# A change to a kernel

A Trainium2 kernel in raw Bass. Each change is traced through the code before it is run; then its result is given, and at the end why.

## The inputs

From the reference program:

~~~python
kernel_name = 'mk_seq_preln_d4_jaxref_r8_d32b67'
~~~

The reference program's inputs, by name, type and shape:

~~~text
L0_attn_hidden_states: float32 [2, 1024, 128]
L0_attn_w_attn: float32 [128, 384]
L0_attn_b_attn: float32 [384]
L0_attn_w_proj: float32 [128, 128]
L0_attn_b_proj: float32 [128]
L0_ffn_w_gate: int32 [384, 128]
L0_ffn_w_up: int32 [384, 128]
L0_ffn_w_down: int32 [128, 384]
L1_attn_Wq: float32 [128, 128]
L1_attn_bq: float32 [128]
L1_attn_Wk: float32 [128, 128]
L1_attn_bk: float32 [128]
L1_attn_Wv: float32 [128, 128]
L1_attn_bv: float32 [128]
L1_ffn_base_W: float32 [128, 128]
L1_ffn_base_b: float32 [128]
L1_ffn_shared_A: float32 [16, 128]
L1_ffn_shared_B: float32 [128, 16]
L1_ffn_routed_A: float32 [6, 16, 128]
L1_ffn_routed_B: float32 [6, 128, 16]
L1_ffn_router_W: float32 [6, 128]
L1_ffn_router_b: float32 [6]
L2_attn_Wq: float32 [128, 128]
L2_attn_bq: float32 [128]
L2_attn_Wk: float32 [128, 128]
L2_attn_bk: float32 [128]
L2_attn_Wv: float32 [128, 128]
L2_attn_bv: float32 [128]
L2_attn_Wo: float32 [128, 128]
L2_attn_bo: float32 [128]
L2_ffn_gate_w: float32 [128, 8]
L2_ffn_w1: float32 [8, 128, 256]
L2_ffn_b1: float32 [8, 256]
L2_ffn_w2: float32 [8, 256, 128]
L2_ffn_b2: float32 [8, 128]
L2_ffn_ln_g: float32 [8, 128]
L2_ffn_ln_b: float32 [8, 128]
L3_attn_W_qkv: float32 [128, 3072]
L3_attn_RF: float32 [16, 64, 64]
L3_attn_W_out: float32 [1024, 128]
L3_attn_b_out: float32 [128]
L3_ffn_gate_w: float32 [8, 128]
L3_ffn_w1: float32 [8, 512, 128]
L3_ffn_w2: float32 [8, 128, 512]
L3_ffn_w3: float32 [8, 512, 128]
~~~

## The kernel

This version passes the check below. Parts that the changes do not touch are left out, as marked.

~~~python
import itertools
from contextlib import ExitStack
import numpy as np
import concourse.bass as bass
from concourse import mybir
F32 = mybir.dt.float32
BF16 = mybir.dt.bfloat16
F32R = mybir.dt.float32r
I32 = mybir.dt.int32
ALU = mybir.AluOpType
ACT = mybir.ActivationFunctionType
AX = mybir.AxisListType
P = 128
B, S, D = 2, 1024, 128
T = B * S
NT = T // P
CH = 512
# ... lines 18 to 25 left out
class Norm:
    def __init__(self, nc, m, k, before, biased, counted):
        self.nc, self.m, self.k, self.before, self.biased, self.counted = nc, m, k, before, biased, counted
        self.early = before.early
        self.banks, self.bias_late = (6, 7), False
        self.split, self.splits_before = None, m.splits
# ... lines 32 to 36 left out
    def split_xnT(self):
        self.split = tuple(self.m.rounded.take(name, [P, T], F32R) for name in ("x_high", "x_low"))
        self.m.splits += 1
        return self.split
# ... lines 41 to 46 left out
    def done(self, c):
# ... lines 48 to 57 left out
    def statistics(self, dve, c):
# ... lines 59 to 62 left out
        for t in range(c * TPC, (c + 1) * TPC):
            last = nc.vector.bn_stats(m.stats[:, t, :], m.x[:, t, :])
        last.then_inc(m.ln_var, 1)
        dve.wait_ge(m.ln_var, 2 * self.value(c) - 1)
        for t in range(c * TPC, (c + 1) * TPC):
            last = nc.vector.bn_aggr(m.meanvar[:, t, :], m.stats[:, t, :])
        last.then_inc(m.ln_var, 1)
    def normalise(self, dve, c):
# ... lines 71 to 73 left out
        for t in range(c * TPC, (c + 1) * TPC):
            last = nc.vector.tensor_scalar(m.xn[:, t, :], m.x[:, t, :], m.meanvar[:, t, 0:1],
                                           m.rstd[:, t:t + 1], ALU.subtract, ALU.mult)
        last.then_inc(m.ln_xn, 1)
    def gpsimd(self, pool, bias):
# ... lines 79 to 87 left out
        for c in range(NC):
            if self.split:
                cs = slice(c * CH, (c + 1) * CH)
                high, low = self.split
                pool.wait_ge(m.x_high_set, self.split_value(c))
                nc.gpsimd.tensor_tensor(low[:, cs], m.xnT[:, cs], high[:, cs].bitcast(F32), ALU.subtract).then_inc(m.x_low_set, 1)
            if bias is not None and not self.bias_late:
                self.add_bias(pool, bias, c)
    def add_bias(self, pool, bias, c):
# ... lines 97 to 101 left out
        nc.gpsimd.tensor_tensor(xs, xs, bias.unsqueeze(1).broadcast_to([P, TPC, D]), ALU.add).then_inc(m.biased, 1)
    def wait_xnT(self, pe, c):
# ... lines 104 to 109 left out
        while self.turned < min(c + 2, NC):
# ... lines 111 to 114 left out
            for j in range(TPC):
                last = nc.tensor.transpose(m.ps[:, self.banks[n % len(self.banks)], j * P:(j + 1) * P], m.xn[:, n * TPC + j, :], m.ident[:, :])
            last.then_inc(m.ln_turned, 1)
            self.turned += 1
        pe.wait_ge(m.ln_xnT, self.value(c))
        if self.split:
            pe.wait_ge(m.x_low_set, self.split_value(c))
    def copy_xnT(self, act, c):
        nc, m = self.nc, self.m
        while self.copied < min(c + 1, NC):
            n = self.copied
            act.wait_ge(m.ln_turned, self.value(n))
            nc.scalar.activation(m.xnT[:, n * CH:(n + 1) * CH], m.ps[:, self.banks[n % len(self.banks)], :], ACT.Copy).then_inc(m.ln_xnT, 1)
            if self.split:
                act.wait_ge(m.ln_xnT, self.value(n))
                nc.scalar.activation(self.split[0][:, n * CH:(n + 1) * CH], m.xnT[:, n * CH:(n + 1) * CH], ACT.Copy).then_inc(m.x_high_set, 1)
            self.copied += 1
def l0_attn(nc, m, A, sem, sb, norm):
    H, HD, PAD, GH = 16, 8, 32, 4
    G = H // GH
    UNITS = B * G
    TB = S // P
    QC = S // CH
    SLOTS_Q, SLOTS_K = (0, 0, 0, 1, 1, 2), (0, 1, 2, 1, 0, 0)
    RUNS = [[(0, 0, 1, 3), (1, 3, 1, 2), (2, 5, 1, 1)], [(0, 0, 1, 1), (0, 4, 1, 2), (1, 1, 2, 2), (2, 2, 1, 1)]]
    STACKED = HD * len(SLOTS_Q)
    HALF = 64
# ... lines 142 to 147 stand in the diff
    bv = sb("l0a_bv", [P, D])
    weight = sb("l0a_weight", [P, S])
    identb = sb("l0a_identb", [P, P], BF16)
    before = sb("l0a_before", [P, 2, P], BF16)
    parts = sb("l0a_parts", [P, 3, 2, 2 * CH], BF16)
    vones = sb("l0a_vones", [P, NT, H, HD + 1])
    qs = sb("l0a_qs", [P, BUFS, 2, S], BF16)
    ks = sb("l0a_ks", [P, BUFS, 2, S], BF16)
    negmax = sb("l0a_negmax", [P, 2, 2, GH, TB])
    nrest = sb("l0a_nrest", [P, GH, TB])
    nparts = sb("l0a_nparts", [P, 2, TB, GH * 3], BF16)
    mrows = sb("l0a_mrows", [GH * 3, 2, S], BF16)
    ring = sb("l0a_ring", [P, RING - 1, GH, CH])
# ... lines 161 to 166 stand in the diff
    parts_out = [sem(f"l0a_parts_out{b}") for b in range(B)]
    w_in, w_all = norm.loads(7)
    v_ones, cleared, tails_in = sem("l0a_v_ones"), sem("l0a_cleared"), sem("l0a_tails_in")
    p_mm, high_set, rest_set, mid_set, low_set = (sem(f"l0a_{n}") for n in ("p_mm", "high_set", "rest_set", "mid_set", "low_set"))
    v_mm, v_set = sem("l0a_v_mm"), sem("l0a_v_set")
# ... lines 172 to 178 stand in the diff
    GROUPS = [(qc, kt) for qc in range(QC) for kt in range(TB - 1, TPC * qc - 1, -1)]
    NG = len(GROUPS)
    LAST = [max(n for n, g in enumerate(GROUPS) if g[0] == qc) for qc in range(QC)]
    PIECES = [(i, pair, j) for i in range(TB) for pair in range(2) for j in range(0, S - i * P, CH)]
    NP = len(PIECES)
    def probs(g):
        i = g % RING
        return m.xnT[:, :].rearrange("p (h n) -> p h n", h=GH) if i == 0 else ring[:, i - 1, :, :]
    def width(n):
        qc, kt = GROUPS[n]
        return min(CH, P * (kt + 1) - CH * qc)
    def piece_width(n):
        i, _, j = PIECES[n]
        return min(CH, S - i * P - j)
    HALVES = 2 * NG
    def window(u):
        return (0, HALVES - 10) if u == 1 else ((u - 1) * HALVES - 10, (u - 1) * HALVES + HALVES - 10)
    def pieces_at():
        at = {}
        for u in range(1, UNITS):
            first, end = window(u)
            span = [2 * width(h // 2 % NG) + 300 for h in range(first, end)]
            cost = [2 * piece_width(n) + 150 for n in range(NP)]
            n = spent = gone = 0
            for h, t in zip(range(first, end), span):
                gone += t
                while n < NP and (spent + cost[n] / 2) * sum(span) <= gone * sum(cost):
                    at.setdefault(h, []).append((u, n))
                    spent += cost[n]
                    n += 1
            assert n == NP
# ... lines 210 to 227 stand in the diff
    def schedule():
        yield from (("max", 0, n) for n in range(NP))
        yield from ((what, 0, 0) for what in ("split", "turn_max", "take_max"))
        due = {}
        for u in range(UNITS):
            for n in range(NG):
# ... lines 234 to 240 stand in the diff
                    for what, late in (("take_num", 1), ("turn_num", 3), ("divide", 4)):
                        due.setdefault(at + 2 * LAG + late, []).append((what, u, LAST.index(n)))
            if u:
                for what, late in (("split", 0), ("turn_max", 1), ("take_max", 2)):
                    due.setdefault(window(u)[1] + late, []).append((what, u, 0))
        for at, pieces in PIECES_AT.items():
            due[at][1:1] = [("max", u, n) for u, n in pieces]
        for at in sorted(due):
            yield from due[at]
    def sync(sp):
# ... lines 251 to 253 left out
        sp.dma_start(bv[:, :], A["L0_attn_bv"].broadcast_to([P, D])).then_inc(w_in, 16)
        sp.dma_start(weight[:, :], A["L0_attn_weight"]).then_inc(w_in, 16)
        sp.dma_start(identb[:, :], A["L0_attn_ident"]).then_inc(w_in, 16)
        sp.dma_start(before[:, :, :], A["L0_attn_before"]).then_inc(w_in, 16)
        ones = A["L0_attn_tail"][STACKED:LONG, :].unsqueeze(1).broadcast_to([LONG - STACKED, 2, S])
        for buf in range(BUFS):
            for e in range(2):
                sp.dma_start(ks[HALF * e + STACKED:HALF * e + LONG, buf, :, :], ones).then_inc(tails_in, 16)
        for c in range(NC):
            for j in range(2):
                sp.wait_ge(low_set, 2 * c + j + 1)
                for part, slot, step, n in RUNS[j]:
                    dst = scratch[j, slot:slot + step * (n - 1) + 1:step, :, c * CH:(c + 1) * CH].rearrange("s f t -> f s t")
                    src = parts[:, part, j, c % 2 * CH:(c % 2 + 1) * CH].unsqueeze(1).broadcast_to([P, n, CH])
                    sp.dma_start(dst, src).then_inc(parts_out[c // QC], 16)
            if c == QC - 1:
                for u in range(BUFS):
# ... lines 271 to 276 left out
    def maxima(sp, u):
        sp.wait_ge(mrows_set, u + 1)
        for h in range(GH):
            rows = qs[HALF * (h % 2) + STACKED:HALF * (h % 2) + LONG, u % BUFS, h // 2, :]
            sp.dma_start(rows, mrows[3 * h:3 * h + 3, u % 2, :]).then_inc(mrows_in[u % BUFS], 16)
    def stack(sp, u):
        b, g = divmod(u, G)
        sp.wait_ge(parts_out[b], OUT)
        if u >= BUFS:
            sp.wait_ge(s_mm, 2 * HALVES * (u - BUFS + 1))
        for j, to in enumerate((qs, ks)):
            src = scratch[j].rearrange("s (r h) t -> (s r) h t", h=H)
            for e in range(2):
                first = g * GH + e
# ... lines 291 to 313 stand in the diff
            norm.wait_xnT(pe, c)
            for j in range(2):
                n = 2 * c + j
                if n >= 4:
                    pe.wait_ge(rest_set, n - 3)
                nc.tensor.matmul(m.ps[:, n % 4, :], w[:, j, :], m.xnT[:, c * CH:(c + 1) * CH], start=True, stop=True).then_inc(p_mm, 1)
            if c:
                pe.wait_ge(v_set, c)
            for t in range(c * TPC, (c + 1) * TPC):
                mm = nc.tensor.matmul(m.ps[:, 4, t % TPC * P:(t % TPC + 1) * P], m.xnT[:, t * P:(t + 1) * P], w[:, 2, :], start=True, stop=True)
# ... lines 324 to 326 left out
        pe.wait_ge(tails_in, 16 * 2 * BUFS)
        def scores_by_query(u, n):
            i, pair, j = PIECES[n]
            k = u * NP + n
            if n == 0:
                pe.wait_ge(stack_in[u % BUFS], STACK * (u // BUFS + 1))
# ... lines 333 to 335 left out
            wd = piece_width(n)
            for e in range(2):
                rows = slice(HALF * e, HALF * e + STACKED)
                mm = nc.tensor.matmul(m.ps[:, bank + e, 0:wd], qs[rows, u % BUFS, pair, i * P:(i + 1) * P],
                                      ks[rows, u % BUFS, pair, i * P + j:i * P + j + wd], start=True, stop=(j > 0), skip_group_check=True)
            if j == 0:
                for e in range(2):
                    mm = nc.tensor.matmul(m.ps[:, bank + e, 0:P], identb[:, :], before[:, 0, :], start=False, stop=True, skip_group_check=True)
            mm.then_inc(a_mm, 1)
        in_bank7 = {"num": 0, "max": 0}
        def turn_maxima(u, _):
# ... lines 347 to 349 left out
            in_bank7["max"] += 1
            for i in range(TB):
                mm = nc.tensor.transpose(m.ps7b[0:GH * 3, i * P:(i + 1) * P], nparts[:, u % 2, i, :], identb[:, :])
            mm.then_inc(n_turned, 1)
        def scores_by_key(u, at):
            n, p = at
            qc, kt = GROUPS[n]
            h = u * HALVES + 2 * n + p
            if n == 0 and p == 0:
# ... lines 359 to 380 stand in the diff
                else:
                    pe.wait_ge(cleared, 1)
            for h in range(GH):
                mm = nc.tensor.matmul(m.ps[PAD * h:PAD * h + HD + 1, 6, 0:wd], vones[:, b * TB + kt, u % G * GH + h, :],
                                      probs(u * NG + n)[:, h, 0:wd], start=(kt == TB - 1), stop=(n == LAST[qc]), skip_group_check=True)
            mm.then_inc(pv_mm, 1)
        def turn_numerators(u, qc):
            k = u * QC + qc
            pe.wait_ge(num_out, k + 1)
# ... lines 390 to 393 left out
            for j in range(TPC):
                mm = nc.tensor.transpose(m.ps[:, 7, j * P:(j + 1) * P], numT[:, k % 2, j * P:(j + 1) * P], m.ident[:, :])
            mm.then_inc(num_turned, 1)
        do = {"max": scores_by_query, "turn_max": turn_maxima, "exp": scores_by_key, "times_v": times_v, "turn_num": turn_numerators}
        for what, u, n in schedule():
            if what in do:
                do[what](u, n)
        pe.wait_ge(max_set, NP * UNITS)
        for c in range(NC):
            pe.wait_ge(o_set, min(UNITS * QC, (c // QC + 1) * G * QC))
            for j in range(TPC):
                mm = nc.tensor.transpose(m.ps[:, c, j * P:(j + 1) * P], o[:, c * TPC + j, :], m.ident[:, :])
# ... lines 406 to 411 left out
    def scalar(act):
        def high(n):
# ... lines 414 to 418 left out
            nc.scalar.activation(parts[:, 0, n % 2, cs], m.ps[:, n % 4, :], ACT.Identity, bias=bqk[:, n % 2:n % 2 + 1]).then_inc(high_set, 1)
        def mid(n):
            cs = slice(n // 2 % 2 * CH, (n // 2 % 2 + 1) * CH)
            act.wait_ge(rest_set, n + 1)
            nc.scalar.activation(parts[:, 1, n % 2, cs], rest[:, n % 2, :], ACT.Copy).then_inc(mid_set, 1)
        high(0)
        for n in range(2 * NC):
            if n + 1 < 2 * NC and n + 1 != 2 * QC:
                high(n + 1)
# ... lines 428 to 433 stand in the diff
            wd = width(n)
            if g >= RING:
                act.wait_ge(pv_mm, g - RING + 1)
            for e in range(2):
                act.wait_ge(s_mm, 2 * (2 * g + p) + e + 1)
                nc.scalar.activation(probs(g)[:, 2 * p + e, 0:wd], m.ps[:, 4 + e, 0:wd], ACT.Exp, scale=SCALE).then_inc(exps, 1)
        def take_numerators(u, qc):
            k = u * QC + qc
            act.wait_ge(pv_mm, u * NG + LAST[qc] + 1)
            if k >= 2:
                act.wait_ge(num_turned, k - 1)
            nc.scalar.activation(numT[:, k % 2, :], m.ps[:, 6, :], ACT.Copy).then_inc(num_out, 1)
        def take_maxima(u, _):
            act.wait_ge(n_turned, u + 1)
            nc.scalar.activation(mrows[:, u % 2, :], m.ps7b[0:GH * 3, :], ACT.Copy).then_inc(mrows_set, 1)
        do = {"exp": exp, "take_num": take_numerators, "take_max": take_maxima}
        for what, u, n in schedule():
            if what in do:
                do[what](u, n)
        for c in range(NC):
# ... lines 454 to 456 left out
            nc.scalar.activation(oT, m.ps[:, c, :], ACT.Copy).then_inc(oT_set, 1)
    def vector(dve, after):
        def left_of_high(n):
# ... lines 460 to 464 left out
            nc.vector.scalar_tensor_tensor(out=rest[:, n % 2, :], in0=m.ps[:, n % 4, :], scalar=bqk[:, n % 2:n % 2 + 1],
                                           in1=parts[:, 0, n % 2, cs], op0=ALU.add, op1=ALU.subtract).then_inc(rest_set, 1)
        left_of_high(0)
        for n in range(2 * NC):
# ... lines 469 to 472 left out
            if n % 2:
                dve.wait_ge(v_mm, c + 1)
                dve.wait_ge(v_ones, 1)
                nc.vector.tensor_tensor(vones[:, c * TPC:(c + 1) * TPC, :, 0:HD], m.ps[:, 4, :].rearrange("p (t h e) -> p t h e", h=H, e=HD),
                                        bv[:, :].rearrange("p (h e) -> p h e", e=HD).unsqueeze(1).broadcast_to([P, TPC, H, HD]), ALU.add).then_inc(v_set, 1)
            dve.wait_ge(mid_set, n + 1)
            nc.vector.tensor_tensor(parts[:, 2, n % 2, cs], rest[:, n % 2, :], parts[:, 1, n % 2, cs], ALU.subtract).then_inc(low_set, 1)
# ... lines 480 to 483 left out
        def maximum(u, n):
# ... lines 485 to 488 left out
            nc.vector.tensor_reduce(negmax[:, u % 2, j // CH, 2 * pair:2 * pair + 2, i], m.ps[:, bank:bank + 2, 0:piece_width(n)], AX.X, ALU.max,
                                    negate=True).then_inc(max_set, 1)
        def split_maxima(u, _):
# ... lines 492 to 501 left out
            nc.vector.tensor_tensor(nrest[:, :, :], mine, part(0), ALU.subtract).then_inc(nsplit, 1)
            dve.wait_ge(nsplit, 4 * u + 3)
            nc.vector.tensor_copy(part(1), nrest[:, :, :]).then_inc(nsplit, 1)
            dve.wait_ge(nsplit, 4 * u + 4)
            nc.vector.tensor_tensor(part(2), nrest[:, :, :], part(1), ALU.subtract).then_inc(nparts_set, 1)
        def divide(u, qc):
            k = u * QC + qc
            b, g = divmod(u, G)
            dve.wait_ge(num_turned, k + 1)
            turned = m.ps[:, 7, :].rearrange("p (t h e) -> p t h e", h=GH, e=PAD)
            r = rec[:, k % 2, :].rearrange("p (t h) -> p t h", h=GH)
            nc.vector.reciprocal(r, turned[:, :, :, HD]).then_inc(rec_set, 1)
            dve.wait_ge(rec_set, k + 1)
# ... lines 515 to 525 stand in the diff
        for c in range(NC):
            dve.wait_ge(y_mm, c + 1)
            dve.wait_ge(m.biased, norm.biased_value(c))
            xs = m.x[:, c * TPC:(c + 1) * TPC, :]
            nc.vector.tensor_tensor(xs, m.ps[:, c, :].rearrange("p (j d) -> p j d", d=D), xs, ALU.add).then_inc(x_done, 1)
            after(dve, c)
    return Part([(x_done, norm.done(c)) for c in range(NC)], tensor=tensor, vector=vector, scalar=scalar, gpsimd=gpsimd, sync=sync,
                before_norm={"gpsimd": set_ones}, bias="L0_attn_b_proj")
def l0_ffn(nc, m, A, sem, sb, norm):
    F = 384
    FT = F // P
    SCALE = 1.0 / 127.0
# ... lines 538 to 548 left out
    def dequantise(dve):
        dve.wait_ge(w_in, w_all)
        nc.vector.tensor_scalar(w[:, :, :], wi[:, :, :], SCALE, None, ALU.mult).then_inc(w_scaled, 1)
    def tensor(pe):
# ... lines 553 to 561 left out
        def down(c):
            if c >= 2:
                pe.wait_ge(x_done, norm.done(c - 2))
            for f in range(FT):
                pe.wait_ge(h_done, c * FT + f + 1)
                for j in range(TPC):
                    mm = nc.tensor.matmul(m.ps[:, 4 + c % 2, j * P:(j + 1) * P], hT[:, c % 2, f, j * P:(j + 1) * P],
                                          w[:, 2, f * P:(f + 1) * P], start=(f == 0 and j == 0), stop=(f == FT - 1), skip_group_check=True)
# ... lines 570 to 596 left out
    return Part([(x_done, norm.done(c)) for c in range(NC)], tensor=tensor, vector=vector, scalar=scalar, sync=sync,
                before_norm={"vector": dequantise})
def l1_attn(nc, m, A, sem, sb, norm):
    H, HD = 16, 8
    HB = NT // 2
    SCALE = HD ** -0.5
# ... lines 603 to 618 left out
    step, exps, x_done = sem("l1a_step"), sem("l1a_exps"), sem("l1a_x_done")
    ORDER = [t for half in range(2) for pos in range(2) for t in range(pos * HB + half * TPC, pos * HB + half * TPC + TPC)]
    def sync(sp):
# ... lines 622 to 626 left out
        sp.dma_start(bias[:, 0, :], A["L1_attn_bkv"][0:1, :].broadcast_to([P, D])).then_inc(w_in, 16)
        sp.dma_start(bias[:, 1, :], A["L1_attn_bkv"][1:2, :].broadcast_to([P, D])).then_inc(w_in, 16)
        sp.dma_start(bias[:, 4, :], A["L1_attn_bkv"][1:2, :].broadcast_to([P, D])).then_inc(w_in, 16)
    def widen(dve):
        dve.wait_ge(w_in, w_all)
        for j in range(2):
            ins = nc.vector.tensor_copy(bwide[:, j, :], bcol[:, j:j + 1].broadcast_to([P, P]))
# ... lines 634 to 641 left out
    def take_rotated(act):
        act.wait_ge(rot_mm, 1)
        nc.scalar.activation(w[:, 2:4, :].rearrange("p a b -> p (a b)"), m.ps[:, 0, 0:2 * P], ACT.Copy)
        nc.scalar.activation(bias[:, 2:4, :].rearrange("p a b -> p (a b)"), m.ps[:, 0, 2 * P:4 * P], ACT.Copy).then_inc(rot_set, 1)
    def tensor(pe):
        pe.wait_ge(rot_set, 1)
        for n, t in enumerate(ORDER):
# ... lines 649 to 652 left out
            width = 2 * D if t < HB else 3 * D
            nc.tensor.matmul(m.ps[:, n % 4, 0:width], m.xnT[:, t * P:(t + 1) * P], cols, start=True, stop=True).then_inc(mm_done, 1)
    def scalar(act):
        norm.copy_xnT(act, NC - 1)
        for half in range(2):
            act.wait_ge(step, STEPS * half + 4)
            nc.scalar.activation(ex[:, :, :], sc[:, :, :], ACT.Exp, scale=SCALE).then_inc(exps, 1)
    STEPS = 11
    def vector(dve, after):
# ... lines 662 to 671 left out
        for half in range(2):
# ... lines 673 to 683 left out
            then(nc.vector.tensor_tensor(sc[:, :, :], sc[:, :, :], mx[:, :].unsqueeze(1).broadcast_to([P, 2, TPC * H]), ALU.subtract))
# ... lines 685 to 688 left out
            dve.wait_ge(exps, half + 1)
# ... lines 690 to 692 left out
            weight = lambda j: ex[:, j, :].rearrange("p (t h) -> p t h", h=H).unsqueeze(3).broadcast_to([P, TPC, H, HD])
            split = lambda a: a.rearrange("p t (h e) -> p t h e", e=HD)
# ... lines 695 to 704 left out
def l1_ffn(nc, m, A, sem, sb, norm):
# ... lines 706 to 720 left out
    h_mm, step, exps = sem("l1f_h_mm"), sem("l1f_step"), sem("l1f_exps")
    h_set, turned, hT_set = sem("l1f_h_set"), sem("l1f_turned"), sem("l1f_hT_set")
    y_mm, x_done = sem("l1f_y_mm"), m.x_done
    def sync(sp):
        for dst, name in ((wa, "L1_ffn_wa"), (wb, "L1_ffn_wb"), (base, "L1_ffn_base")):
            sp.dma_start(dst[:, :], A[name]).then_inc(w_in, 16)
        sp.dma_start(rb[:, :], A["L1_ffn_rb"].broadcast_to([P, E])).then_inc(w_in, 16)
    def tensor(pe):
# ... lines 729 to 736 left out
        for c in range(NC + 1):
# ... lines 738 to 744 left out
            if c:
                b = c - 1
                pe.wait_ge(hT_set, b + 1)
                if b >= 2:
                    pe.wait_ge(x_done, norm.done(b - 2))
# ... lines 750 to 755 left out
    def scalar(act):
        norm.copy_xnT(act, NC - 1)
        act.wait_ge(step, STEP_D)
        nc.scalar.activation(e_[:, :, :], e_[:, :, :], ACT.Exp).then_inc(exps, 1)
        for c in range(NC):
# ... lines 761 to 763 left out
            nc.scalar.activation(hT[:, c % 2, :], m.ps[0:HID, 4 + c % 2, :], ACT.Copy).then_inc(hT_set, 1)
    STEP_D = 3 + RANK_STEPS
    def vector(dve, after):
# ... lines 767 to 787 left out
        dve.wait_ge(exps, 1)
# ... lines 789 to 811 left out
def l2_attn(nc, m, A, sem, sb, norm):
    H, HD = 16, 8
    G = H // 4
    PAD = 32
# ... lines 816 to 825 left out
    low, expd = (early[:, n * 2 * CH:(n + 1) * 2 * CH].rearrange("p (a b) -> p a b", a=2) for n in range(2))
# ... lines 827 to 831 left out
    at = sb("l2a_at", [P, 2, G, 4 * P])
# ... lines 833 to 842 left out
    qm_set, a_mm, a_set, s_mm, s_set = (sem(f"l2a_{n}") for n in ("qm_set", "a_mm", "a_set", "s_mm", "s_set"))
# ... lines 844 to 846 left out
    def sync(sp):
# ... lines 848 to 850 left out
        sp.dma_start(bv[:, :], A["L2_attn_bv"].broadcast_to([P, D])).then_inc(w_in, 16)
# ... lines 852 to 859 left out
    def gpsimd(pool):
        pool.wait_ge(own_set, 1)
        for t in range(NT):
# ... lines 863 to 866 left out
            nc.gpsimd.tensor_tensor(qm[:, t % 2, :, :], phi[:, 0, t * P:(t + 1) * P].unsqueeze(1).broadcast_to([P, 4, P]),
                                    own[:, :].unsqueeze(2).broadcast_to([P, 4, P]), ALU.mult).then_inc(qm_set, 1)
            if 1 <= t <= NC:
                norm.add_bias(pool, m.bias_of["L2_attn_bo"], t - 1)
    def tensor(pe):
# ... lines 872 to 895 left out
        def scores(t):
            pe.wait_ge(qm_set, t + 1)
            for g in range(G):
                if t:
                    pe.wait_ge(a_set, G * (t - 1) + g + 1)
                rows = slice(PAD * g, PAD * (g + 1))
                nc.tensor.matmul(m.ps[:, g, :], phi[rows, 1, t * P:(t + 1) * P], qm[rows, t % 2, :, :], start=True, stop=True).then_inc(a_mm, 1)
        def add_state(t):
            if t:
                pe.wait_ge(s_set, t)
            nc.tensor.matmul(m.ps[:, 7, 0:H * VW], ktok[:, t, :], vpad[:, t, :, 0:VW], start=(t % TB == 0), stop=True,
                             skip_group_check=True).then_inc(s_mm, 1)
        def numerators(t):
# ... lines 909 to 915 left out
            for g in range(G):
                pe.wait_ge(a_set, G * t + g + 1)
                for j in range(4):
                    mm = nc.tensor.matmul(m.ps[PAD * j:PAD * (j + 1), 4, g * P:(g + 1) * P], vpad[:, t, 4 * g + j, :],
                                          at[:, t % 2, g, j * P:(j + 1) * P], start=(t % TB == 0 and g == 0), stop=(g == G - 1),
                                          skip_group_check=True)
# ... lines 922 to 929 left out
        def project(c):
            pe.wait_ge(o_set, (c + 1) * TPC)
            if c:
                pe.wait_ge(x_done, norm.done(c - 1))
# ... lines 934 to 952 left out
    def scalar(act):
# ... lines 954 to 960 left out
        for c in range(NC):
            act.wait_ge(k_turned, c + 1)
            nc.scalar.activation(ktok[:, c * TPC:(c + 1) * TPC, :].rearrange("p t d -> p (t d)"), m.ps[:, 5, :], ACT.Copy).then_inc(ktok_set, 1)
        def oT_copy(c):
            act.wait_ge(o_turned, c + 1)
            nc.scalar.activation(oT[:, :], m.ps[:, 6, :], ACT.Copy).then_inc(oT_set, 1)
        for t in range(NT):
# ... lines 968 to 970 left out
            nc.scalar.activation(numT[:, t % 2, :], m.ps[:, 4, :], ACT.Copy).then_inc(n_out, 1)
# ... lines 972 to 974 left out
    def vector(dve, after):
        def lower(n):
# ... lines 977 to 979 left out
            nc.vector.tensor_scalar(low[:, n % 2, :], m.ps[:, n % 4, :], bqk[:, n % 2:n % 2 + 1], 0.0, ALU.add, ALU.min).then_inc(lowered, 1)
# ... lines 981 to 983 left out
        for n in range(2 * NC):
            if n + 1 < 2 * NC:
                lower(n + 1)
            if n % 2:
# ... lines 988 to 991 left out
                nc.vector.tensor_tensor(vpad[:, ts, :, 0:HD], m.ps[:, 4, :].rearrange("p (t h e) -> p t h e", h=H, e=HD),
                                        bv[:, :].rearrange("p (h e) -> p h e", e=HD).unsqueeze(1).broadcast_to([P, TPC, H, HD]), ALU.add).then_inc(v_set, 1)
# ... lines 994 to 1000 left out
        def mask_scores(t):
            if t >= 2:
                dve.wait_ge(n_mm, t - 1)
            for g in range(G):
                dve.wait_ge(a_mm, G * t + g + 1)
                nc.vector.tensor_tensor(at[:, t % 2, g, :].rearrange("p (j q) -> p j q", q=P), m.ps[:, g, :].rearrange("p (j q) -> p j q", q=P),
                                        causal[:, :].unsqueeze(1).broadcast_to([P, 4, P]), ALU.mult).then_inc(a_set, 1)
        def mask_state(t):
            dve.wait_ge(s_mm, t + 1)
            nc.vector.tensor_tensor(state[:, (t + 1) % 2, :, 0:VW], m.ps[:, 7, 0:H * VW].rearrange("p (h e) -> p h e", e=VW),
                                    hmask[:, :].unsqueeze(2).broadcast_to([P, H, VW]), ALU.mult).then_inc(s_set, 1)
        def divide(t):
# ... lines 1013 to 1018 left out
            nc.vector.tensor_tensor(o[:, t, :].rearrange("p (h e) -> p h e", e=HD), turned[:, :, 0:HD],
                                    rec[:, t % 2, :].unsqueeze(2).broadcast_to([P, H, HD]), ALU.mult).then_inc(o_set, 1)
# ... lines 1021 to 1038 left out
def l2_ffn(nc, m, A, sem, sb, norm):
# ... lines 1040 to 1060 left out
    logits, step, exps = sem("l2f_logits"), sem("l2f_step"), sem("l2f_exps")
# ... lines 1062 to 1067 left out
    def sync(sp):
        sp.dma_start(gate[:, :], A["L2_ffn_gate_w"]).then_inc(small_in, 16)
        sp.dma_start(lnb[:, :], A["L2_ffn_ln_b"]).then_inc(small_in, 16)
        sp.dma_start(b2[:, :, :].rearrange("p e d -> p (e d)"), A["L2_ffn_b2"].broadcast_to([P, E * D])).then_inc(small_in, 16)
        sp.dma_start(lng[:, :, :].rearrange("p e d -> p (e d)"), A["L2_ffn_ln_g"].broadcast_to([P, E * D])).then_inc(small_in, 16)
# ... lines 1073 to 1137 left out
    def scalar(act):
        norm.copy_xnT(act, NC - 1)
        act.wait_ge(step, 2 + RANK_STEPS)
        nc.scalar.activation(gap[:, :], gap[:, :], ACT.Exp).then_inc(exps, 1)
        def turn(c):
            act.wait_ge(turned, c + 1)
            nc.scalar.activation(wteT[:, c * CH:(c + 1) * CH], m.ps[0:E, 6 + c % 2, :], ACT.Copy).then_inc(wteT_set, 1)
# ... lines 1145 to 1165 left out
    def gpsimd(pool):
# ... lines 1167 to 1169 left out
        def add_b2(i, k):
            c = k % NC
            nc.gpsimd.tensor_tensor(xb[:, k % 4, :, :], m.xn[:, c * TPC:(c + 1) * TPC, :],
                                    b2[:, expert(i, k), :].broadcast_to([P, TPC, D]), ALU.add).then_inc(xb_done, 1)
# ... lines 1174 to 1176 left out
        def body(i, k, n, last=False):
# ... lines 1178 to 1193 left out
        last = E // 2 - 1
        for k in range(UNROLL):
            body(last, k, None, last=(k >= UNROLL - 2))
        for k in (UNROLL - 2, UNROLL - 1):
            pool.wait_ge(zn_done, last * UNROLL + (k + 1))
            times_g(last, k)
    def vector(dve, after):
# ... lines 1201 to 1212 left out
        dve.wait_ge(exps, 1)
# ... lines 1214 to 1239 left out
        def shift(i, k, last=False):
# ... lines 1241 to 1280 left out
def l3_attn(nc, m, A, sem, sb, norm):
# ... lines 1282 to 1285 left out
    sb("rounded", [P, ROUNDED])
# ... lines 1287 to 1293 left out
    rows = sb("l3a_rows", [P, 2])
# ... lines 1295 to 1306 left out
    recip, high, rest = (phik[:, n // 2, n % 2 * CH:(n % 2 + 1) * CH] for n in range(3))
# ... lines 1308 to 1313 left out
    s_mm = sem("l3a_s_mm")
# ... lines 1315 to 1324 left out
    N_REC = 7
# ... lines 1326 to 1329 left out
    def sync(sp):
# ... lines 1331 to 1334 left out
        sp.dma_start(rows[:, :], A["L3_attn_rows"]).then_inc(w_in, 16)
# ... lines 1336 to 1342 left out
    def tensor(pe):
# ... lines 1344 to 1357 left out
        def phi_k_xn(n):
# ... lines 1359 to 1365 left out
            if t == TB - 1:
                mm.then_inc(s_mm, 1)
# ... lines 1368 to 1396 left out
        def normaliser(c):
# ... lines 1398 to 1402 left out
            for r in range(RT):
                g = 32 * (r % 4)
                mm = nc.tensor.matmul(m.ps[g:g + 32, 2, :], knorm[:, b, r, :], phiq[:, c % 2, r, :], start=(r < 4), stop=(r >= 4),
                                      skip_group_check=True)
# ... lines 1407 to 1420 left out
        def finish(c):
            pe.wait_ge(n_rec, N_REC * (c + 1))
            pe.wait_ge(tail_act, 2 * (c // (NC // B)) + 2)
            if c:
                pe.wait_ge(x_done, norm.done(c - 1))
# ... lines 1426 to 1448 left out
    def scalar(act):
        for n in range(4):
            act.wait_ge(prod, n + 1)
            nc.scalar.activation(wrf_high[:, 4 * n:4 * n + 4, :].rearrange("p a b -> p (a b)"), m.ps[:, n, :], ACT.Copy).then_inc(prod_high, 1)
    def low_products(dve):
        dve.wait_ge(w_in, w_all)
        nc.vector.tensor_copy(sel[:, :, :], sel_in).then_inc(sel_set, 1)
        for n in range(4):
            dve.wait_ge(prod_high, n + 1)
            flat = lambda a: a[:, 4 * n:4 * n + 4, :].rearrange("p a b -> p (a b)")
            nc.vector.tensor_tensor(flat(wrf_low), m.ps[:, n, :], flat(wrf_high).bitcast(F32), ALU.subtract).then_inc(prod_low, 1)
    def scalar_main(act):
        def s_copy(b):
            act.wait_ge(s_mm, b + 1)
# ... lines 1463 to 1479 left out
        def tail_copy(b, dst, n):
            act.wait_ge(tail_mm, n)
            nc.scalar.activation(dst.rearrange("p (a b) c -> p a (b c)", a=2), m.ps[:, 6:8, :], ACT.Copy).then_inc(tail_act, 1)
# ... lines 1483 to 1494 left out
    def vector(dve, after):
        def knorms(b):
            dve.wait_ge(s_out, b + 1)
            nc.vector.tensor_tensor(knorm[:, b, :, :], kmask[:, :, :], s_sb[:, b, :, D:SW].broadcast_to([P, RT, 32]), ALU.mult).then_inc(knorm_set, 1)
        def mask_kv(b):
            dve.wait_ge(tail_mm, 3 * b + 2)
            nc.vector.tensor_tensor(kv[:, :, :], m.ps[:, 6:8, :].rearrange("p a (b c) -> p (a b) c", c=P),
                                    blocks[:, :].unsqueeze(1).broadcast_to([P, RT, P]), ALU.mult).then_inc(tail_dve, 1)
        def reciprocals(c, step):
            done = N_REC * c
# ... lines 1505 to 1512 left out
            elif step == 5:
                dve.wait_ge(n_rec, done + 4)
                nc.vector.tensor_copy(high.bitcast(F32R), recip).then_inc(n_rec, 1)
                nc.vector.tensor_scalar(rest, recip, rows[:, 1:2], None, ALU.mult).then_inc(n_rec, 1)
            elif step == 6:
                if c >= 2:
                    dve.wait_ge(b_mm, (c - 1) * RT)
                dve.wait_ge(n_rec, done + 6)
                nc.vector.scalar_tensor_tensor(out=rn[:, c % 2, :], in0=high, scalar=rows[:, 0:1], in1=rest, op0=ALU.mult, op1=ALU.add).then_inc(n_rec, 1)
# ... lines 1522 to 1545 left out
def l3_ffn(nc, m, w_dram, gate_dram, sem, sb, sb_late, norm):
# ... lines 1547 to 1566 left out
    PIECES = 4
    SPLIT_AT = {(1, 2): 0, (2, 0): 1, (2, 2): 2, (3, 0): 3}
    exps = sem("l3f_exps")
# ... lines 1570 to 1584 left out
    def tensor(pe):
        pe.wait_ge(gate_in, gate_all)
        for t in range(NT):
            if t % TPC == 0:
                norm.wait_xnT(pe, t // TPC)
            last = nc.tensor.matmul(m.ps[:, 5, t * E:(t + 1) * E], m.xnT[:, t * P:(t + 1) * P], gate[:, :], start=True, stop=True)
        last.then_inc(logits, 1)
# ... lines 1592 to 1607 left out
        def down(i, k):
            u, c = divmod(k, NC)
            pe.wait_ge(y_done, i * (2 * NC) + (k + 1))
            for f in range(FT):
                pe.wait_ge(h_done, i * (2 * NC * FT) + (k * FT + f + 1 + 2))
                for j in range(TPC):
                    last = nc.tensor.matmul(m.ps[:, 4 + k % 2, j * P:(j + 1) * P], hT[:, k % 2, f, j * P:(j + 1) * P],
                                            w[:, u, W2 + f * P:W2 + (f + 1) * P], start=(f == 0 and j == 0),
                                            stop=(f == FT - 1), skip_group_check=True)
            last.then_inc(down_done, 1)
# ... lines 1618 to 1626 left out
    def scalar(act):
        def split_w(u, q):
            nc.scalar.activation(w_high[:, u, columns(q)], w[:, u, columns(q)], ACT.Copy).then_inc(w_high_set, 1)
# ... lines 1630 to 1635 left out
        def routing_exps():
            act.wait_ge(shifted, 1)
            nc.scalar.activation(e1[:, :, :], d1[:, :, :], ACT.Exp, scale=-1.0).then_inc(exps, 1)
            act.wait_ge(shifted, 2)
            nc.scalar.activation(e2[:, :, :], d2[:, :, :], ACT.Exp, scale=-1.0).then_inc(exps, 1)
        def body(i, last, first=False):
# ... lines 1642 to 1656 left out
    def vector(dve, after):
        dve.sem_inc(h_done, 2)
        dve.sem_inc(y_done, 2)
        def low(out, whole, high, done):
            return nc.vector.tensor_tensor(out, whole, high.bitcast(F32), ALU.subtract).then_inc(done, 1)
# ... lines 1662 to 1673 left out
        def distances():
            nc.vector.tensor_tensor(d1[:, :, :], bc(r.first[:, :]), L[:, :, :], ALU.subtract).then_inc(shifted, 1)
# ... lines 1676 to 1684 left out
        def weights():
            dve.wait_ge(exps, 2)
# ... lines 1687 to 1706 left out
        def outputs(i, k):
# ... lines 1708 to 1710 left out
            for j in range(TPC):
                t = c * TPC + j
                last = nc.vector.scalar_tensor_tensor(out=m.x[:, t, :], in0=m.ps[:, 4 + k % 2, j * P:(j + 1) * P],
                                                      scalar=wte[:, t, bass.ds(i * 2 + u, 1)], in1=m.x[:, t, :],
                                                      op0=ALU.mult, op1=ALU.add)
            last.then_inc(y_done, 1)
        def body(i, last, first=False):
# ... lines 1718 to 1770 left out
class Arena:
    def __init__(self, area):
        self.area, self.used = area, 0
    def fresh(self):
        self.used = 0
        return self.take
    def take(self, name, shape, dt=F32):
        size = {F32: 4, F32R: 4, I32: 4, BF16: 2}[dt]
        words = (int(np.prod(shape[1:])) * size + 31) // 32 * 8
        assert self.used + words <= self.area.shape[1], (name, self.used, words)
        flat = self.area[0:shape[0], self.used:self.used + words]
        self.used += words
        flat = (flat if dt in (F32, F32R) else flat.bitcast(dt))[:, 0:int(np.prod(shape[1:]))]
        if len(shape) == 2:
            return flat
        names = "abcd"[:len(shape) - 1]
        return flat.rearrange(f"p ({' '.join(names)}) -> p {' '.join(names)}", **{n: k for n, k in zip(names[1:], shape[2:])})
def program(nc, A, out, parts):
    with ExitStack() as ctx:
        def sb(name, shape, dt=F32):
            return ctx.enter_context(nc.sbuf_tensor(name, shape, dt))
        def sem(name):
            return ctx.enter_context(nc.semaphore(name))
        m = Memory()
        m.ps = ctx.enter_context(nc.psum_tensor("ps", [P, 8, 512], F32))
# ... lines 1796 to 1801 left out
        m.ident = sb("ident", [P, P])
# ... lines 1803 to 1817 left out
        with nc.sbuf_tensor("arena0", [P, ARENAS[0]], F32) as area0:
            arenas[0] = Arena(area0)
        m.rounded = Arena(sb("rounded", [P, ROUNDED], F32R))
# ... lines 1821 to 1845 left out
        last = built[-1][1]
# ... lines 1847 to 1851 left out
        def _(sp):
# ... lines 1853 to 1855 left out
            sp.dma_start(m.ident[:, :], A["ident"]).then_inc(m.consts_in, 16)
            sp.dma_start(m.descending[:, :], A["descending"]).then_inc(m.consts_in, 16)
            for n, name in enumerate(BIASES):
                m_bias = m.bias[:, n, :]
                sp.dma_start(m_bias, A[name].broadcast_to([P, D])).then_inc(m.consts_in, 16)
# ... lines 1861 to 1867 left out
            for c in range(NC):
                sp.wait_ge(*last.ready[c])
# ... lines 1870 to 1872 left out
        def _(pe):
# ... lines 1874 to 1879 left out
        def _(dve):
# ... lines 1881 to 1886 left out
        def _(act):
# ... lines 1888 to 1892 left out
        def _(pool):
# ... lines 1894 to 1902 left out
def layouts(a):
# ... lines 1904 to 1923 left out
    before = np.where(np.tril(np.ones((P, P)), -1) > 0, -1e30, 0)
# ... lines 1925 to 1972 left out
    rows = np.zeros((4, 32, 2), np.float32)
# ... lines 1974 to 1991 left out
~~~

## The check

Each version is built for the chip and then run in the instruction-level simulator with its race detector on. The run must end, and the outputs must be finite and agree with the reference within bounds. A version can fail by a data race, a semaphore race, a deadlock, NaN or inf, wrong values, a read of memory that it has not written, or a refusal by the build. The simulator fills memory that was never written with NaN and refuses most reads of bytes that still belong to an earlier tile.

## Change 1, to the kernel above

~~~diff
--- before.py
+++ after.py
@@ -142,6 +142,10 @@
     LONG = STACKED + 3
     SCALE = HD ** -0.5
     BUFS, RING, LAG = 3, 6, 3
+    sb("rounded", [P, 2 * S + P])
+    m.rounded.fresh()
+    log_high, log_low = (m.rounded.take(f"l0a_log_{n}", [P, S], F32R) for n in ("high", "low"))
+    identr = m.rounded.take("l0a_identr", [P, P], F32R)
     w = sb("l0a_w", [P, 3, D])
     wo = sb("l0a_wo", [P, D])
     bqk = sb("l0a_bqk", [P, 2])
@@ -161,6 +165,7 @@
     numT = sb("l0a_numT", [P, 2, CH])
     rest = numT
     rec = sb("l0a_rec", [P, 2, TPC * GH])
+    logw = ring[:, 0, :, :].rearrange("p h n -> p (h n)")[:, 0:S]
     o = m.xn
     oT = numT[:, 0, :]
     scratch = A["scratch"]
@@ -172,7 +177,8 @@
     stack_in = [sem(f"l0a_stack_in{n}") for n in range(BUFS)]
     mrows_in = [sem(f"l0a_mrows_in{n}") for n in range(BUFS)]
     a_mm, max_set, nsplit, nparts_set, n_turned, mrows_set = (sem(f"l0a_{n}") for n in ("a_mm", "max_set", "nsplit", "nparts_set", "n_turned", "mrows_set"))
-    s_mm, exps, weighed_v, weighed_p = (sem(f"l0a_{n}") for n in ("s_mm", "exps", "weighed_v", "weighed_p"))
+    s_mm, exps, weighed = (sem(f"l0a_{n}") for n in ("s_mm", "exps", "weighed"))
+    log_steps = sem("l0a_log_steps")
     pv_mm, num_out, num_turned, rec_set, o_set = (sem(f"l0a_{n}") for n in ("pv_mm", "num_out", "num_turned", "rec_set", "o_set"))
     o_turned, oT_set, y_mm = (sem(f"l0a_{n}") for n in ("o_turned", "oT_set", "y_mm"))
     x_done = m.x_done
@@ -210,18 +216,13 @@
         return at
     PIECES_AT = pieces_at()
     def shares():
-        by_pool, pool, dve = set(), 0.0, 0.0
+        by_pool, pool, gone = set(), 0.0, 0.0
         for h in range(UNITS * HALVES):
-            dve += sum(150 + 1.04 * 2 * piece_width(n) for _, n in PIECES_AT.get(h, ()))
-            u, n = divmod(h // 2, NG)
-            if h % HALVES == 0:
-                dve += 4000
-            k = 2 * width(n)
-            if pool + 100 + 2.45 * k <= dve + 160 + 1.2 * k:
+            k = 2 * width(h // 2 % NG)
+            gone += 1.8 * k
+            if pool <= gone:
                 by_pool.add(h)
                 pool += 100 + 2.45 * k
-            else:
-                dve += 160 + 1.2 * k
         return by_pool
     BY_POOL = shares()
     POOL_COUNT = list(itertools.accumulate(h in BY_POOL for h in range(UNITS * HALVES)))
@@ -234,7 +235,6 @@
                 for p in range(2):
                     at = 2 * (u * NG + n) + p
                     due.setdefault(at, []).insert(0, ("exp", u, (n, p)))
-                    due.setdefault(at + 2, []).append(("weigh", u, (n, p)))
                 at = 2 * (u * NG + n)
                 due.setdefault(at + 2 * LAG + 1, []).append(("times_v", u, n))
                 if n in LAST:
@@ -291,23 +291,31 @@
                 sp.dma_start(to[HALF * e:HALF * e + STACKED, u % BUFS, :, :],
                              src[:, first:first + 3:2, b * S:(b + 1) * S]).then_inc(stack_in[u % BUFS], 16)
     STACK, OUT = 16 * 4, 16 * QC * (len(RUNS[0]) + len(RUNS[1]))
-    def weigh(eng, engine, u, n, p, done):
+    def weight_at(n):
         qc, kt = GROUPS[n]
+        return CH * qc - P * kt + S - P
+    def weigh(pool, u, n, p):
         h = u * HALVES + 2 * n + p
         k = width(n)
         e = probs(u * NG + n)[:, 2 * p:2 * p + 2, 0:k]
-        at = CH * qc - P * kt + S - P
-        eng.wait_ge(exps, 2 * h + 2)
-        engine.tensor_tensor(e, e, weight[:, at:at + k].unsqueeze(1).broadcast_to([P, 2, k]), ALU.mult).then_inc(done, 1)
+        at = weight_at(n)
+        pool.wait_ge(exps, 2 * h + 2)
+        nc.gpsimd.tensor_tensor(e, e, weight[:, at:at + k].unsqueeze(1).broadcast_to([P, 2, k]), ALU.mult).then_inc(weighed, 1)
     def set_ones(pool):
         nc.gpsimd.memset(vones[:, :, :, HD:HD + 1], 1.0).then_inc(v_ones, 1)
     def gpsimd(pool):
         pool.wait_ge(w_in, w_all)
+        pool.wait_ge(log_steps, 1)
+        nc.gpsimd.tensor_scalar(logw, weight[:, :], 1e-30, None, ALU.max).then_inc(log_steps, 1)
+        pool.wait_ge(log_steps, 3)
+        nc.gpsimd.tensor_scalar(logw, logw, 1 / SCALE, None, ALU.mult).then_inc(log_steps, 1)
+        pool.wait_ge(log_steps, 5)
+        nc.gpsimd.tensor_tensor(log_low, logw, log_high.bitcast(F32), ALU.subtract).then_inc(log_steps, 1)
         for u in range(UNITS):
             for n in range(NG):
                 for p in range(2):
                     if u * HALVES + 2 * n + p in BY_POOL:
-                        weigh(pool, nc.gpsimd, u, n, p, weighed_p)
+                        weigh(pool, u, n, p)
     def tensor(pe):
         pe.wait_ge(w_in, w_all)
         for c in range(NC):
@@ -359,22 +367,34 @@
                 pe.wait_ge(mrows_in[u % BUFS], 16 * GH * (u // BUFS + 1))
             wd = width(n)
             diagonal = kt // TPC == qc
+            with_log = h not in BY_POOL
             for e in range(2):
                 rows = slice(HALF * e, HALF * e + LONG)
                 if h:
                     pe.wait_ge(exps, 2 * h - 1 + e)
                 mm = nc.tensor.matmul(m.ps[:, 4 + e, 0:wd], ks[rows, u % BUFS, p, kt * P:(kt + 1) * P],
-                                      qs[rows, u % BUFS, p, CH * qc:CH * qc + wd], start=True, stop=not diagonal, skip_group_check=True)
+                                      qs[rows, u % BUFS, p, CH * qc:CH * qc + wd], start=True, stop=not (diagonal or with_log), skip_group_check=True)
+                if not (diagonal or with_log):
+                    mm.then_inc(s_mm, 1)
+            if with_log:
+                pe.wait_ge(log_steps, 6)
+            for e in range(2):
+                if with_log:
+                    at = weight_at(n)
+                    nc.tensor.matmul(m.ps[:, 4 + e, 0:wd], identr, log_high[:, at:at + wd], start=False, stop=False, skip_group_check=True)
+                    mm = nc.tensor.matmul(m.ps[:, 4 + e, 0:wd], identr, log_low[:, at:at + wd], start=False, stop=not diagonal, skip_group_check=True)
                 if diagonal:
                     mm = nc.tensor.matmul(m.ps[:, 4 + e, wd - P:wd], identb[:, :], before[:, 1, :], start=False, stop=True, skip_group_check=True)
-                mm.then_inc(s_mm, 1)
+                if diagonal or with_log:
+                    mm.then_inc(s_mm, 1)
         def times_v(u, n):
             b = u // G
             qc, kt = GROUPS[n]
             wd = width(n)
-            done = POOL_COUNT[u * HALVES + 2 * n + 1]
-            pe.wait_ge(weighed_p, done)
-            pe.wait_ge(weighed_v, u * HALVES + 2 * n + 2 - done)
+            last = u * HALVES + 2 * n + 1
+            pe.wait_ge(weighed, POOL_COUNT[last])
+            if last not in BY_POOL or last - 1 not in BY_POOL:
+                pe.wait_ge(exps, 2 * (last if last not in BY_POOL else last - 1) + 2)
             if kt == TB - 1:
                 if u * QC + qc:
                     pe.wait_ge(num_out, u * QC + qc)
@@ -428,6 +448,12 @@
             mid(n)
             if n + 1 == 2 * QC:
                 high(n + 1)
+        nc.scalar.activation(identr, m.ident[:, :], ACT.Copy).then_inc(log_steps, 1)
+        act.wait_ge(log_steps, 2)
+        nc.scalar.activation(logw, logw, ACT.Ln).then_inc(log_steps, 1)
+        act.wait_ge(log_steps, 4)
+        nc.scalar.activation(log_high, logw, ACT.Copy).then_inc(log_steps, 1)
+        act.wait_ge(log_steps, 6)
         def exp(u, at):
             n, p = at
             g = u * NG + n
@@ -515,11 +541,7 @@
             t0 = b * TB + qc * TPC
             nc.vector.tensor_tensor(o[:, t0:t0 + TPC, g * GH * HD:(g + 1) * GH * HD].rearrange("p t (h e) -> p t h e", e=HD),
                                     turned[:, :, :, 0:HD], r.unsqueeze(3).broadcast_to([P, TPC, GH, HD]), ALU.mult).then_inc(o_set, 1)
-        def weigh_mine(u, at):
-            n, p = at
-            if u * HALVES + 2 * n + p not in BY_POOL:
-                weigh(dve, nc.vector, u, n, p, weighed_v)
-        do = {"max": maximum, "split": split_maxima, "weigh": weigh_mine, "divide": divide}
+        do = {"max": maximum, "split": split_maxima, "divide": divide}
         for what, u, n in schedule():
             if what in do:
                 do[what](u, n)
~~~

### Trace

**Step 1. The hunks, in order.**
- Setup: `sb("rounded", [P, 2 * S + P])` is the first take in this part. Then come `m.rounded.fresh()` and F32R takes `log_high`, `log_low`, `identr`.
- `logw` is the first S words of `ring[:, 0]`.
- Semaphores: `weighed_v` and `weighed_p` become `weighed`, and `log_steps` is new.
- `shares()` gets a new formula, which changes `BY_POOL` and `POOL_COUNT`.
- `schedule()` loses "weigh".
- `weigh` runs on Pool only, and `weight_at` is split out.
- `gpsimd` gains three instructions that build the log table.
- `scores_by_key` gains log matmuls into banks 4 and 5 and reorders the `s_mm` increments. `times_v` gets new waits.
- `scalar` gains identr, Ln and Copy. `vector` loses `weigh_mine`.

**Step 2. Where do the F32R tables lie?** `arena0` is closed before `m.rounded = Arena(sb("rounded", ...))`, so the rounded tensor appears to take arena 0's first bytes. `l3_attn` also reserves "rounded" in its arena.
The takes are 1024 + 1024 + 128 = 2176 words, and the reservation is 2S + P = 2176 words. Each take is a multiple of 8 words, so there is no padding. Nothing taken afterwards from arena 0 touches the tables, provided this part uses arena 0. The lines that choose the arena are left out.

**Step 3. Space.** The part's words are w 384, wo 128, bqk 8, bv 128, weight 1024, identb 64, before 128, parts 3072, vones 2304, qs 3072, ks 3072, negmax 128, nrest 32, nparts 96, mrows 1024, ring 10240, numT 1024, rec 32. That is 25960 words, and with 2176 added it is 28136 words, or 112544 bytes.
`ARENAS[0]` and `ROUNDED` are left out. `split_xnT` takes two [P, T] tables, 4096 words, from the same rounded arena, so `ROUNDED` holds 2176. The arena's own limit stays open.

**Step 4. Does leaving `m.rounded.used` at 2176 harm later parts?** Their `fresh` calls are not printed. Several parts take from this arena, which would need resets of their own. This is open but not a shown fault.

**Step 5. The `log_steps` chain.**
- ACT copies identr: 1.
- Pool waits 1, max: 2.
- ACT waits 2, Ln: 3.
- Pool waits 3, multiply: 4.
- ACT waits 4, Copy to `log_high`: 5.
- Pool waits 5, subtract: 6.
- ACT and PE wait 6.

Each increment follows a wait on the one before, so no count can be met by a different increment. Pool's first step reads `weight` behind `pool.wait_ge(w_in, w_all)`. The Q7 cores are not ordered among themselves, but every Pool step here waits on ACT, which waited on Pool's previous step.
Can it hang? ACT needs `p_mm`, `rest_set` and the DVE split, none of which waits on Pool's table. PE first waits on `log_steps` in `scores_by_key`, after its projections. It closes.

**Step 6. Who writes `m.ident` before ACT reads it?** The sync queue's DMA does, with `consts_in`. ACT waits on results of `p_mm`, whose matmuls follow `norm.wait_xnT`, whose transposes read `m.ident`. ACT's read therefore comes after that DMA through PE.

**Step 7. `logw` against the ring.** `probs(g)` uses `ring[:, 0]` when g % 6 = 1, first at g = 1. The writer is ACT's exp, which follows `act.wait_ge(log_steps, 6)`. The last reader of `logw` is Pool's subtraction, which makes the count 6. No overlap in time.

**Step 8. Operands.** GpSimd touches only SBUF. `log_high` is written as F32R by ACT, `log_low` as F32R by Pool, and identr as F32R by ACT, so all three matmul operands are written in their own type. Both sides of each log matmul are F32R with K = 128 and M = 128, at partition 0, with output in one bank.
Offsets: qc=0, kt=7 gives at=0, width 512. qc=0, kt=3 gives at=512, width 512. qc=0, kt=0 gives at=896, width 128, ending at 1024. qc=1, kt=7 gives at=512, width 512; kt=4 gives at=896, width 128. All are in bounds.

**Step 9. Is the arithmetic the same?** identr.T @ log gives log[p, q], the same placement as the old product. ACT applies `scale=SCALE`, and the table holds ln(w)/SCALE, so the result is w·exp. A zero weight becomes 1e-30, ln is -69.1, the table holds about -195, and the exp factor is about 1e-30.
Masked entries still receive -1e30 and give 0. High plus low keeps the rounding small. A negative weight would be lost, but the printed lines do not show the weight's values. The ones column in `vones` sees the same weights, so the denominator agrees.

**Step 10. PSUM flags.** For each e: the first matmul has start=True, and the log and mask matmuls have start=False. Banks 4 and 5 are separate, so interleaving e=0 and e=1 clears nothing of the other's. Per the Trainium skill's PSUM page, the start clears its own bank only. The ks matmul writes 128 output partitions and all wd columns, so the later ones add everywhere.

**Step 11. `s_mm` counts.** Plain half: two increments in the first loop, none in the second. Log or diagonal half: none in the first, two in the second. That is always 2 per half, in order e=0, e=1. ACT waits `2 * (2 * g + p) + e + 1`, for h=0 values 1 and 2, for the last half 2·HALVES·UNITS.
In a log or diagonal half, PE now waits for exps 2h before finishing e=0 of half h. ACT reaches exps 2h from half h-1 alone, already counted in `s_mm`. No cycle. `stack` waits on `s_mm`, and the increment sits on a matmul after the qs/ks reader. MATMULs complete in program order, by the tensor engine page.

**Step 12. `shares` and `times_v`.** At h=0, n=0, width 512, k=1024: gone 1843, pool 0, so Pool takes it and pool = 2609. At h=1 gone is 3686, taken, pool 5218. At h=2 gone is 5530, taken, pool 7826. At h=3 gone is 7373, so it goes to the log.
For g=1, last=3: `weighed` ≥ 3 covers half 2, and exps ≥ 8 covers half 3. With last in Pool and last-1 not, exps ≥ 2·last covers last-1, and `weighed` covers last. With both in Pool the weighed count covers both. Pool works in h order, so the count matches.

**Step 13. Waits lost with DVE's weighing.** `rest` is `numT`: DVE's last read of `rest` precedes its maxima and `split_maxima`, whose `nparts_set` leads through PE's turn, `mrows_in` and scores to ACT's numT write. xnT slot 0 was read by PE's projections before the `s_mm` that ACT waits on. Ring reuse keeps `act.wait_ge(pv_mm, g - RING + 1)`. For g=6 the schedule puts `times_v(0)` at 7, before exp at 12, so no stall cycle. `due[at][1:1]` still finds exp at index 0.

**Step 14. Weighing.** No fault is met in the printed lines. What remains open is the arena in use, the unseen arena size, the reset of the rounded arena by later parts, and the sign of the weights. The riskiest new access is Pool's and ACT's use of ring slot 0 as `logw`, closed by `act.wait_ge(log_steps, 6)` before the first exp. The forecast is a pass.

Verdict before the run: it passes the check (chance of passing: 80 in 100).

### Result

The version passed the check. It also gave the right result on a Trainium2 chip.

## Why change 1 passed

A near version failed with a data race:

~~~text
RaceCondition: Single-core race (core 0)
WRITE(rounded) without proper synchronization with prior op READ(arena0) that updates None to 16, but this WRITE only waited on None >= 0. The prior op is SDMA packets on HWDGE queue of SP (qSPDynamicHW) engines 0,1,2,3,4,5,6,7,8,9,10,11,12,13,14,15 (#49 on engine 0).
Prior Instruction I-109 :  SP DMACopy wait:S[l0a_low_set]>=5 out=[dt.bfloat16@scratch_set+1024:[[2048, 128], [262144, 3], [1, 512]]] in=[dt.bfloat16@arena0_set+3728:[[65800, 128], [0, 3], [1, 512]]] queue=qSPDynamicHW mode=Copy oob_is_err=True cce_op=AluOpType.bypass single_packet=False ant_dge_precooked=True  update:S[l0a_parts_out1]+=16
[cut]
~~~

From that version to this one:

~~~diff
--- before.py
+++ after.py
@@ -143,4 +143,8 @@
     SCALE = HD ** -0.5
     BUFS, RING, LAG = 3, 6, 3
+    sb("rounded", [P, 2 * S + P])
+    m.rounded.fresh()
+    log_high, log_low = (m.rounded.take(f"l0a_log_{n}", [P, S], F32R) for n in ("high", "low"))
+    identr = m.rounded.take("l0a_identr", [P, P], F32R)
     w = sb("l0a_w", [P, 3, D])
     wo = sb("l0a_wo", [P, D])
@@ -165,8 +169,4 @@
     o = m.xn
     oT = numT[:, 0, :]
-    sb("rounded", [P, 2 * S + P])
-    m.rounded.fresh()
-    log_high, log_low = (m.rounded.take(f"l0a_log_{n}", [P, S], F32R) for n in ("high", "low"))
-    identr = m.rounded.take("l0a_identr", [P, P], F32R)
     scratch = A["scratch"]
     parts_out = [sem(f"l0a_parts_out{b}") for b in range(B)]
~~~

The easiest place to break is the placement of the tables. `m.rounded` is a second tensor over bytes of `arena0`: `with nc.sbuf_tensor("arena0", ...)` ends before `sb("rounded", [P, ROUNDED], F32R)`. The part's takes avoid those bytes only because `sb("rounded", [P, 2 * S + P])` is its first take, reserving words 0 to 2175, exactly the three tables' 1024 + 1024 + 128 words.

The near version made that reservation later, after `o` and `oT`. `w`, `wo`, `bqk`, `bv`, `weight`, `identb` and `before` then fill 384 + 128 + 8 + 128 + 1024 + 64 + 128 = 1864 words, so `parts` starts at bf16 element 3728. That is the message's `arena0_set+3728`. Its `l0a_low_set>=5` with `parts_out1` is c = 2, j = 0, a DMA reading words 1864 to 2119. `identr` lies at 2048 to 2175 and `log_low` at 1024 to 2047, so both overlap it.

The message does not print the writer. It is likely ACT's copy into `identr`, which waits on no `parts_out[1]`.

The deciding rule comes from the code and the message: two names share these bytes, and only the order of takes keeps them apart. Within the tables, the `log_steps` counts 1 to 6 order each write and read.

The trace in hindsight. The forecast was right. Step 2 decided it: rounded lies on arena 0's first bytes, and 2176 reserved words match 2176 taken. The closing step ranked `logw` as riskiest, while the near run points to the placement that step 2 covers. Step 3's 28136 words recount correctly, and the near message's row of 65800 bf16, or 32900 words, gives the arena limit that step 3 left open, if the size is the same here. Step 6 rests partly on left-out lines of `wait_xnT`. The pass settles, for this check, the doubts about the arena in use (step 2), later parts' resets (step 4) and the sign of the weights (step 9).

To carry over. When a change places tables in an area that physically overlaps another allocator's area, compute both offsets in words and check that the reservation is taken at the same offset as the tables, not only that its size matches.
